# A change to a kernel

A Trainium2 kernel in raw Bass. Each change is traced through the code before it is run; then its result is given, and at the end why.

## The inputs

From the reference program:

~~~python
kernel_name = 'mk_conv_attn_hybrid_d4_conv_nchw512_r4_86b449'
~~~

The reference program's inputs, by name, type and shape:

~~~text
x: float32 [16, 128, 32, 32]
L0_conv_conv_w: float32 [128, 8, 3, 3]
L0_conv_bn1_gamma: float32 [128]
L0_conv_bn1_beta: float32 [128]
L0_conv_bn2_gamma: float32 [128]
L0_conv_bn2_beta: float32 [128]
L0_conv_prelu_a: float32 [128]
L1_conv_w_qkv: float32 [384, 128]
L1_conv_w_dw: float32 [384, 1, 5, 5]
L1_conv_w_pw: float32 [48, 8, 8]
L1_conv_w_proj: float32 [128, 256]
L1_conv_bn_gamma: float32 [128]
L1_conv_bn_beta: float32 [128]
L2_attn_wq_s: float32 [128, 128]
L2_attn_wk_s: float32 [128, 128]
L2_attn_wv_r: float32 [128, 32]
L2_attn_wq_r: float32 [128, 128]
L2_attn_wk_ret: float32 [16, 16]
L2_attn_w_out: float32 [128, 128]
L2_ffn_router_w: float32 [11, 128]
L2_ffn_W1: float32 [6, 128, 341]
L2_ffn_b1: float32 [6, 341]
L2_ffn_W2: float32 [6, 341, 128]
L2_ffn_b2: float32 [6, 128]
L3_attn_Wq: float32 [128, 4096]
L3_attn_bq: float32 [4096]
L3_attn_Wk: float32 [128, 1024]
L3_attn_bk: float32 [1024]
L3_attn_Wv: float32 [128, 1024]
L3_attn_bv: float32 [1024]
L3_attn_Wo: float32 [1024, 128]
L3_attn_bo: float32 [128]
L3_ffn_gate_w: float32 [1, 128, 8]
L3_ffn_experts: float32 [8, 128, 128]
~~~

## The kernel

This version passes the check below. Parts that the changes do not touch are left out, as marked.

~~~python
from contextlib import ExitStack
import concourse.bass as bass
from concourse import mybir
F32 = mybir.dt.float32
BF16 = mybir.dt.bfloat16
ALU = mybir.AluOpType
ACT = mybir.ActivationFunctionType
AX = mybir.AxisListType
C = 128
B = 16
HW = 32
N = HW * HW
T = B * N
CH = 512
NCH = T // CH
EPS = 1e-5
class Chain:
    def __init__(self, eng, sem, base=0):
        self.eng, self.sem, self.base, self.n = eng, sem, base, 0
# ... lines 20 to 33 left out
    def sb(self, name, shape, dt=F32):
        return self.ctx.enter_context(self.nc.sbuf_tensor(f"{self.tag}_{name}", shape, dt))
    def ps(self, name, shape, dt=F32):
        return self.ctx.enter_context(self.nc.psum_tensor(f"{self.tag}_{name}", shape, dt))
    def sem(self, name):
        self.sems.append(self.nc.alloc_semaphore(f"{self.tag}_{name}"))
        return self.sems[-1]
# ... lines 41 to 54 left out
        s = m.sem("step")
# ... lines 56 to 69 left out
def rsqrt_eps(g, step, K, out, var, eps):
    n = out.shape[-1]
    step(g.tensor_scalar(out, var, float(eps), None, ALU.add))
    step(g.tensor_tensor(out, out, K["neghalf"][:, 0:n], ALU.pow))
def phase_conv(nc, K, D, X):
# ... lines 75 to 78 left out
    with Mem(nc, "conv") as m:
        Y = m.sb("Y", [C, T])
        stats = K["stats"]
        mv = m.sb("mv", [C, B, 2])
        gmask = m.sb("gmask", [C, C])
        sm = m.sb("small", [C, 20, B])
# ... lines 85 to 103 left out
        mask_ready = m.sem("mask_ready")
        img_ready = m.sem("img_ready")
# ... lines 106 to 126 stand in the diff
                    g.dma_start(par[:, i:i + 1], col(D["L0_conv_" + name])).then_inc(par_in, 16)
                g.dma_start(wrow[:, :], D["conv_w"]).then_inc(par_in, 16)
# ... lines 129 to 138 left out
                rsqrt_eps(g, step, K, RG, VG, EPS)
# ... lines 140 to 147 left out
                rsqrt_eps(g, step, K, S2, V2, EPS)
                g.sem_inc(s2_ready, 1)
            @block.tensor
            def _(pe):
# ... lines 152 to 157 left out
                with pe.Fori(0, B // 2) as i:
                    for u in range(2):
                        pe.wait_ge(img_ready, 2 * i + u + 1)
                        for h in range(2):
                            pe.wait_ge(acc_saved, 4 * i + 2 * u + h - 1 + 2)
# ... lines 163 to 169 left out
            def _(v):
# ... lines 171 to 193 left out
                step(v.tensor_scalar(C0, C0, -1.0, None, ALU.mult))
# ... lines 195 to 198 left out
                step(v.tensor_mul(RV, RG, RG))
# ... lines 200 to 206 left out
                step(v.tensor_scalar(A1, RG, S1, None, ALU.mult))
                step(v.tensor_scalar(BB1, C0, M1, S1, ALU.subtract, ALU.mult))
                step(v.tensor_scalar(BB1, BB1, B1v, None, ALU.add))
# ... lines 210 to 224 left out
                step(v.tensor_reduce(SW, wrow[:, :], AX.X, ALU.add, apply_absolute_value=True))
# ... lines 226 to 228 left out
                with v.Fori(0, NCH // 2) as i:
                    for h in range(2):
                        v.wait_ge(acc_saved, 2 * i + h + 1 + 2)
                        v.bn_stats(stats[:, bass.ds(2 * i + h, 1), :],
                                   Y[:, bass.ds((2 * i + h) * CH, CH)]).then_inc(stat_done, 1)
                v.wait_ge(stat_done, NCH)
                step(v.bn_aggr(csum[:, :], stats[:, :, :]))
# ... lines 236 to 238 left out
                v.wait_ge(s2_ready, 1)
                step(v.tensor_mul(S2, S2, SW))
# ... lines 241 to 262 stand in the diff
                a.activation(wtap[:, :, :], wtap[:, :, :], ACT.Sign).then_inc(act, 1)
                a.wait_ge(coef1_ready, 1)
                a.wait_ge(border_ready, 2)
                a.sem_inc(acc_saved, 2)
                def signs(b, u):
                    a.activation(img[u][:, 1:HW + 1, 1:HW + 1],
                                 X[:, bass.ds(b * N, N)].rearrange("c (y x) -> c y x", x=HW), ACT.Sign,
                                 bias=sm[:, 9, bass.ds(b, 1)], scale=sm[:, 8, bass.ds(b, 1)]).then_inc(img_ready, 1)
                def save(b, h):
                    a.wait_ge(acc_ready, 2 * b + h + 1)
                    a.copy(Y[:, bass.ds(b * N + h * CH, CH)], acc[h][:, :]).then_inc(acc_saved, 1)
                signs(0, 0)
                signs(1, 1)
                with a.Fori(0, B // 2 - 1) as i:
                    for u in range(2):
                        save(2 * i + u, 0)
                        save(2 * i + u, 1)
                        signs(2 * i + u + 2, u)
# ... lines 281 to 307 stand in the diff
PATTERN = ((0, 0), (0, 1), (0, 2), (0, 3))
# ... lines 309 to 319 left out
def tap_weights(w_dw):
# ... lines 321 to 325 left out
    for g, (gy, gx) in enumerate(PLACES):
        for t, (py, px) in enumerate(PATTERN):
            y, x = gy + py, gx + px
            if 0 <= y < 5 and 0 <= x < 5 and (y, x) not in seen:
                seen.add((y, x))
                out[t, :, :, :, g] = w[:, :, :, y, x].transpose(2, 0, 1)
    for s, (y, x) in enumerate(SINGLES):
        seen.add((y, x))
# ... lines 334 to 336 left out
def wait_if(eng, sem, value):
    if not isinstance(value, int) or value > 0:
        eng.wait_ge(sem, value)
def over_batches(eng, batch):
    batch(0, 0, 0)
    batch(1, 1, 0)
    with eng.Fori(1, B // 2 - 1) as i:
        for u in range(2):
            batch(2 * i + u, u, 0)
    batch(B - 2, 0, 0)
    batch(B - 1, 1, 1)
# ... lines 348 to 350 left out
        23: [("vk", "base")]}
# ... lines 352 to 358 stand in the diff
    for g in range(TAP_SLOTS):
        yield g, [s for s in SLOT.get(g, ()) if not (last if "base" in s else first)]
def phase_linatt(nc, K, D, X):
    with Mem(nc, "la") as m:
# ... lines 363 to 368 left out
        dwq = m.sb("dwq", [C, N])
# ... lines 370 to 376 left out
        agg = m.sb("agg", [C, 2, N])
        q_base = [m.sb(f"qb{u}", [C, N]) for u in range(2)]
        q_agg = m.sb("qa", [C, N])
# ... lines 380 to 384 left out
        rec = m.sb("rec", [C, CH])
# ... lines 386 to 391 stand in the diff
        tp = [bank[:, :].rearrange("p (r c) -> p r c", c=C) for bank in rb]
        nb = [m.ps(f"nb{u}", [C, CH]) for u in range(2)]
# ... lines 394 to 399 stand in the diff
        rep_in = {p: m.sem(f"rep_in{p}") for p in (1, 2)}
# ... lines 401 to 407 left out
        y_out = [m.sem("y_out0"), m.sem("y_out1")]
# ... lines 409 to 416 left out
        def acc_project(b):
            return 12 * b - 6 if not isinstance(b, int) or b else 0
        def acc_aggregate(b, last):
            return 12 * b + (6 if last else 12)
        def tp_base(b):
            return 10 * b - 4 if not isinstance(b, int) or b else 0
        def tp_aggregate(b, last):
            return 10 * b + (6 if last else 12)
        def vk_base(b):
# ... lines 426 to 434 stand in the diff
                sp.dma_start(dwt[:, :, :, :], D["w_taps"]).then_inc(w_in, 16)
                sp.dma_start(taps[:, :], D["w_qtaps"]).then_inc(w_in, 16)
                def replicate(b, u):
                    for p in (1, 2):
                        sp.wait_ge(acc_saved, 12 * b + 2 * p if not isinstance(b, int) or b else 2 * p + 2)
                        for j in range(4):
# ... lines 441 to 447 stand in the diff
                g.memset(pad[0][:, :, :], 0.0).then_inc(pad_zero, 1)
# ... lines 449 to 461 left out
                g.sem_inc(const_ready, 1)
                with g.Fori(0, B) as b:
                    for h in range(2):
                        g.wait_ge(y_saved, 2 * b + h + 1)
                        g.dma_start(D["proj"][:, bass.ds(b * N + h * CH, CH)], y[h][:, :]).then_inc(y_out[h], 16)
                g.wait_ge(y_out[0], 16 * B)
                g.wait_ge(y_out[1], 16 * B)
# ... lines 469 to 478 stand in the diff
                        if c == 3 and isinstance(b, int) and b == 1:
                            pe.wait_ge(vk_saved, 1)
                        pe.matmul(acc[(c + 2) % 4][:, :], wqkv[:, p, :], X[:, bass.ds(b * N + h * CH, CH)],
# ... lines 482 to 485 left out
                def four_taps(b, n, c, g, last):
                    p, h = c // 2 + 1, c % 2
                    if g == 0 and c < 2:
                        if h == 0:
                            pe.wait_ge(rep_in[1], 256 * b + 256)
                        wait_if(pe, acc_saved, n if last else n + c - 3)
                    if g == NF - 1 and c == 1:
                        pe.wait_ge(rep_in[2], 256 * b + 256)
                        wait_if(pe, acc_saved, n)
                        if not isinstance(b, int) or b:
# ... lines 496 to 521 left out
                def queries(b, n, last):
                    pe.wait_ge(tap_done, TAPS * b + TAPS)
                    wait_if(pe, y_saved, 2 * b)
                    for h in range(2):
                        pe.wait_ge(acc_saved, n + 1 + h)
# ... lines 527 to 530 left out
                def work(step, b, u, last, n_acc):
                    kind = step[0]
                    base = "base" in step
                    if kind == "tp":
# ... lines 535 to 537 left out
                        if c == 0:
                            pe.wait_ge(acc_saved, (acc_project(b) if base else acc_aggregate(b, last)) + 6)
# ... lines 540 to 548 left out
                    elif kind == "vk":
                        tiles = 9 if base else 8
                        n = tp_base(b) if base else tp_aggregate(b, last)
                        pe.wait_ge(acc_saved, n_acc + 2 if base else n_acc)
# ... lines 553 to 557 left out
                    elif kind == "den":
                        pe.wait_ge(vk_saved, vk_aggregate(b, last) + 1)
                        pe.wait_ge(acc_saved, n_acc)
# ... lines 561 to 566 left out
                    elif kind == "nr":
                        h = step[1]
                        pe.wait_ge(rec_ready, b + 1)
                        if h == 0:
                            pe.wait_ge(tp_saved, tp_aggregate(b, True) + 4 if last or isinstance(b, int) and b == B - 2
# ... lines 572 to 585 left out
                    else:
                        h = step[1]
                        pe.wait_ge(o_ready, 4 * b + 2 * h + 2)
                        pe.wait_ge(acc_saved, n_acc + 1)
                        if h == 1:
                            pe.wait_ge(y_saved, 2 * b + 1)
                        pe.matmul(yp[:, :], wproj[:, 0, :], o[0][:, :], start=True, stop=False)
                        pe.matmul(yp[:, :], wproj[:, 1, :], o[1][:, :], start=False, stop=True).then_inc(y_mm, 1)
# ... lines 594 to 599 stand in the diff
                    n = acc_aggregate(b, last)
                    for i, steps in slot_work(isinstance(b, int) and b == 0, last):
                        taps_at(b, n, i, last)
                        for step in steps:
                            work(step, b + 1 if "base" in step else b - 1, 1 - u, False, n)
                    queries(b, n, last)
                over_batches(pe, batch)
                for step in OUTPUTS:
                    work(step, B - 1, 1, True, acc_aggregate(B - 1, True) + 4)
# ... lines 609 to 614 stand in the diff
                step(v.tensor_tensor(pwt[:, :, :, :].rearrange("p a j c -> p (a j) c"),
                                     pwt[:, :, :, :].rearrange("p a j c -> p (a j) c"),
# ... lines 617 to 622 left out
                v.sem_inc(wagg_ready, 1)
                step(v.memset(densel[:, :, :], 0.0))
# ... lines 625 to 630 stand in the diff
                    if kind == "vk":
                        w, s = (u, 0) if base else (2, 1)
# ... lines 633 to 639 left out
                    elif kind == "den":
                        v.wait_ge(den_ready, b + 1)
                        v.tensor_scalar(rec[:, :], dp[:, :], EPS_ATT, None, ALU.add).then_inc(den_read, 1)
# ... lines 643 to 651 left out
                def tap(b, u, t):
# ... lines 653 to 657 left out
                    else:
                        v.wait_ge(tap_done, TAPS * b + t)
                        v.scalar_tensor_tensor(out, image, taps[:, t:t + 1], out, ALU.mult, ALU.add).then_inc(tap_done, 1)
                def statistics(b):
                    for h in range(2):
                        v.wait_ge(y_saved, 2 * b + h + 1)
                        v.bn_stats(stats[:, bass.ds(2 * b + h, 1), :], y[h][:, :]).then_inc(y_stat, 1)
                for step in BASE_STEPS:
                    work(step, 0, 0, False)
                def batch(b, u, last):
                    first = isinstance(b, int) and b == 0
                    t = 0
                    for i, steps in slot_work(first, last):
                        for t in range(t, t + TAPS_AT.get(i, 0)):
                            tap(b, u, t)
# ... lines 673 to 678 stand in the diff
                for step in OUTPUTS:
                    work(step, B - 1, 1, True)
# ... lines 681 to 686 stand in the diff
                    for c in range(6):
                        p, h = divmod(c, 2)
                        if h == 0 and (not isinstance(b, int) or b >= 2):
# ... lines 690 to 695 left out
                        a.copy(interior(u, p, 16 * h, 16), acc[(c + 2) % 4][:, :].rearrange("c (y x) -> c y x", x=HW)).then_inc(acc_saved, 1)
                def chunk(b, c, last):
# ... lines 698 to 700 left out
                    if part == 2:
                        a.activation(q_agg[:, cols], acc[h][:, :], ACT.Relu).then_inc(acc_saved, 1)
                    else:
                        if h == 0:
                            wait_if(a, tp_ready, tp_aggregate(b - 1, False) + 2 * part + 2 if not isinstance(b, int) or b else 0)
                        a.copy(agg[:, part, cols], acc[c][:, :]).then_inc(acc_saved, 1)
                def work(step, b, last):
                    if step[0] == "tp":
# ... lines 709 to 714 left out
                        if p == 1:
                            a.activation(kT[:, lo:hi, :], tp[c % 2][:, 0:hi - lo, :], ACT.Relu).then_inc(tp_saved, 1)
# ... lines 717 to 724 left out
                    elif step[0] == "y":
# ... lines 726 to 728 left out
                        wait_if(a, y_out[h], 16 * b)
# ... lines 730 to 733 left out
                def batch(b, u, last):
                    if not last:
                        project(b + 1, 1 - u)
                    for i, steps in slot_work(isinstance(b, int) and b == 0, last):
                        for c in DRAIN_AT.get(i, ()):
# ... lines 739 to 744 stand in the diff
                for step in OUTPUTS:
                    work(step, B - 1, True)
def phase_linatt_norm(nc, K, D, X):
    with Mem(nc, "lan") as m:
        y = [m.sb(f"y{u}", [C, 2 * N]) for u in range(2)]
# ... lines 750 to 755 left out
        lin_ready, sum_ready = m.sem("lin_ready"), m.sem("sum_ready")
        pool, vec = m.sem("pool"), m.sem("vec")
        W = 2 * N
        NT = T // W
        with nc.Block() as block:
            @block.sync
            def _(sp):
                def load(k, u):
                    sp.dma_start(y[u][:, :], D["proj"][:, bass.ds(k * W, W)]).then_inc(y_in[u], 16)
                load(0, 0)
                load(1, 1)
                with sp.Fori(1, NT // 2) as i:
                    for u in range(2):
                        sp.wait_ge(sum_ready, 2 * i + u - 1)
# ... lines 770 to 779 left out
            def _(v):
                step = Chain(v, vec)
                step(v.bn_aggr(mv[:, :], K["stats"][:, :, :]))
# ... lines 783 to 789 left out
                with v.Fori(0, NT // 2) as i:
                    for u in range(2):
                        v.wait_ge(lin_ready, 2 * i + u + 1)
                        xb = X[:, bass.ds((2 * i + u) * W, W)]
                        v.tensor_add(xb, xb, y[u][:, :]).then_inc(sum_ready, 1)
            @block.scalar
            def _(a):
                a.wait_ge(coef_ready, 1)
                with a.Fori(0, NT // 2) as i:
                    for u in range(2):
                        a.wait_ge(y_in[u], 16 * i + 16)
                        a.activation(y[u][:, :], y[u][:, :], ACT.Identity, bias=T0, scale=S).then_inc(lin_ready, 1)
def over(eng, total, step, r=2, peel=1):
# ... lines 803 to 811 left out
class LayerNorm:
    def __init__(self, m, K, X, r=2):
        self.K, self.X, self.r = K, X, r
# ... lines 815 to 824 left out
    def sync(self, sp, n, u):
        wait_if(sp, self.front_ready, n - self.r + 1)
        sp.dma_start(self.xs[u][:, :], self.X[:, bass.ds(n * CH, CH)]).then_inc(self.staged[u], 16)
# ... lines 828 to 850 left out
    def gpsimd(self, g, n, u):
        g.wait_ge(self.mv_ready, n + 1)
        wait_if(g, self.xt_ready, n - self.r + 1)
        rstd, shift = self.ab[u][:, 0, :], self.ab[u][:, 1, :]
        g.tensor_tensor(rstd, self.mv[u][:, :, 1], self.K["eps"][:, :], ALU.add).then_inc(self.gp, 1)
# ... lines 856 to 858 left out
        g.tensor_tensor(shift, self.mv[u][:, :, 0], rstd, ALU.mult).then_inc(self.gp, 1)
        g.wait_ge(self.gp, 3 * n + 3)
        g.tensor_tensor(shift, shift, self.K["negone"][:, :], ALU.mult).then_inc(self.ab_ready, 1)
    def scalar(self, a, n, u, used=None):
# ... lines 863 to 866 left out
        for r in range(4):
            last = a.activation(self.xt[u][:, r, :], self.front[u][:, r, :], ACT.Identity,
                                bias=self.ab[u][:, 1, r:r + 1], scale=self.ab[u][:, 0, r:r + 1])
# ... lines 870 to 882 left out
def phase_attn_prep(nc, K, D, X):
    R = 4
    with Mem(nc, "ap") as m:
# ... lines 886 to 903 left out
        with nc.Block() as block:
            @block.sync
            def _(sp):
# ... lines 907 to 909 left out
                def store(k, w, last):
# ... lines 911 to 914 left out
                    sp.dma_start(D["u"][:, bass.ds(4 * k, 4), :], us[w][:, :, :]).then_inc(u_out[w], 16)
                over(sp, NCH, store, R)
                for w in range(R):
                    sp.wait_ge(z_out[w], 16 * NCH // R)
                    sp.wait_ge(u_out[w], 16 * NCH // R)
# ... lines 920 to 930 left out
                def step(n, w, last):
                    ln.gpsimd(g, n, w % 2)
                    if not isinstance(n, int) or n > 1:
                        lows(n - 2, (w - 2) % R)
# ... lines 935 to 943 left out
                def step(n, u, last):
                    ln.tensor_back(pe, n, u)
                    if ahead(n):
                        ln.tensor_front(pe, n + 2, u)
                    pe.wait_ge(ln.saved, n + 1)
                    for z, w in enumerate((wq, wk)):
                        wait_if(pe, left1, 2 * n - 1 + z)
                        pe.matmul(pz[z][:, :], w[:, :], xc[u][:, :], start=True, stop=True).then_inc(z_ready, 1)
                    for h in range(2):
                        wait_if(pe, uv_saved, 2 * n - 1 + h)
                        for r in range(2):
                            k = 2 * h + r
                            done = pe.matmul(puv[h][:, r, :], xc[u][:, k * C:(k + 1) * C], wuv[:, :], start=True, stop=True)
                        done.then_inc(uv_ready, 1)
# ... lines 958 to 969 left out
                def step(n, w, last):
                    u = w % 2
                    wait_if(v, uv_ready, 2 * n - 2)
                    ln.vector_save(v, n, xc[u][:, :])
                    if not isinstance(n, int) or n > 0:
                        results(n - 1, (w - 1) % R)
                    if ahead(n):
                        ln.vector_stats(v, n + 2, u)
# ... lines 978 to 992 left out
            def _(a):
                def step(n, w, last):
                    if not isinstance(n, int) or n > 0:
                        mids(n - 1, (w - 1) % R)
                    if not last:
                        ln.scalar(a, n + 1, (w + 1) % 2)
                    if ahead(n, 3):
                        ln.sync(a, n + 3, (w + 1) % 2)
                    for z in range(2):
                        a.wait_ge(z_ready, 2 * n + z + 1)
                        wait_if(a, z_out[w], 16 // R * (n - w))
                        a.activation(part[w][:, z, 0, :], pz[z][:, :], ACT.Copy, scale=SCALE if z == 0 else 1.0).then_inc(high, 1)
# ... lines 1005 to 1025 left out
SUM_AT = (30, 14)
# ... lines 1027 to 1050 left out
def phase_attn(nc, K, D, X):
# ... lines 1052 to 1056 left out
    with Mem(nc, "at") as m:
# ... lines 1058 to 1061 left out
        sums = m.sb("sums", [C, 4, CH])
# ... lines 1063 to 1078 left out
        w_in, const_ready = m.sem("w_in"), m.sem("const_ready")
# ... lines 1080 to 1097 left out
        def side_at(b, what, last=False):
# ... lines 1099 to 1121 left out
        with nc.Block() as block:
            @block.sync
            def _(sp):
# ... lines 1125 to 1136 left out
                def values_of(b, u):
                    sp.dma_start(rvt[u][:, :, :], D["u"][:, bass.ds(8 * b, 8), C:C + RVW]).then_inc(rv_in[u], 16)
                def search_of(b, h):
                    sp.dma_start(ub[h][:, :, :], D["u"][:, bass.ds(8 * b + 4 * h, 4), 0:C]).then_inc(u_in[h], 16)
# ... lines 1141 to 1170 left out
            def _(g):
                for u in range(2):
                    g.memset(ko[u][KQ:KM, :, :], 1.0).then_inc(const_ready, 1)
                def pair(b, i):
# ... lines 1175 to 1177 left out
                    g.tensor_tensor(pairs[i % 2][:, :, :], P[a][:, :, :], P[a + 1][:, :, :], ALU.add).then_inc(pair_done, 1)
                def retrieve(b, h, part, tokens):
# ... lines 1180 to 1199 left out
                    elif part == 3:
                        g.wait_ge(e_ready, 2 * b + h + 1)
                        g.tensor_tensor(sm1[:, :], sim[:, :, 0], sim[:, :, 1], ALU.add).then_inc(esum_ready, 1)
# ... lines 1203 to 1230 left out
            def _(pe):
                pe.wait_ge(w_in, 16)
                pe.wait_ge(const_ready, 2)
                def fill(w, b, u, free, bank):
                    wait_if(pe, side_saved, free)
                    kind = w[0]
                    if kind == "max":
                        s, rest = divmod(w[1], 16)
# ... lines 1239 to 1260 left out
                def score(b, u, k, i):
                    g, j = divmod(k, 8)
                    half, quad = divmod(g, 2)
# ... lines 1264 to 1319 left out
            def _(v):
                def drain(w, b, u, at, bank):
# ... lines 1322 to 1356 left out
                    else:
                        xb = X[:, bass.ds((b - 1) * N + w[1] * CH, CH)]
# ... lines 1359 to 1383 left out
            def _(a):
# ... lines 1385 to 1393 left out
                def save(b, g, what):
                    half, quad = divmod(g, 2)
# ... lines 1396 to 1429 left out
def phase_norm(nc, K, X, Y, tag, tokens=None):
# ... lines 1431 to 1443 left out
                def step(n, u, last):
                    if tokens is None:
                        ln.scalar(a, n, u)
                        return
                    wait_if(a, tok_out[u], 16 // R * (n - u))
                    ln.scalar(a, n, u)
                    a.wait_ge(ln.xt_ready, n + 1)
                    a.dma_start(tokens[bass.ds(n * CH, CH), :].rearrange("(r p) c -> p r c", p=C), ln.xt[u][:, :, :])\
                     .then_inc(tok_out[u], 16)
# ... lines 1453 to 1458 left out
                def step(n, u, last):
                    ln.tensor_back(pe, n, u)
                    if ahead(n, R):
                        ln.tensor_front(pe, n + R, u)
# ... lines 1463 to 1467 left out
                def step(n, u, last):
                    ln.vector_save(v, n, Y[:, bass.ds(n * CH, CH)])
                    if ahead(n, R):
                        ln.vector_stats(v, n + R, u)
# ... lines 1472 to 1477 left out
FT = 16
# ... lines 1479 to 1575 left out
def phase_ffn(nc, K, D, X, Y, wcol, b2w):
    R = 4
    LEAD = 2
    with Mem(nc, "ff") as m:
# ... lines 1580 to 1589 left out
        with nc.Block() as block:
# ... lines 1591 to 1596 left out
            def _(pe):
                pe.wait_ge(w_in, 48)
                def up(b, j):
                    wait_if(pe, h_ready, ITEMS * b + j - R + 1)
                    half, f = divmod(j, FT)
                    pe.matmul(ph[j % R][:, :], w1[:, f, :], Y[:, bass.ds(b * N + half * CH, CH)],
                              start=True, stop=True).then_inc(h_mm, 1)
                def batch(b, u, last):
                    pe.wait_ge(w2_ready, b + 1)
                    for j in range(ITEMS):
                        half, f = divmod(j, FT)
                        if j + LEAD < ITEMS:
                            up(b, j + LEAD)
                        elif not last:
                            up(b + 1, j + LEAD - ITEMS)
                        if f == 0:
                            wait_if(pe, x_ready, 2 * b + half - 1)
                        pe.wait_ge(h_ready, ITEMS * b + j + 1)
                        done = pe.matmul(po[half][:, :], w2s[u][:, f, :], hs[j % R][:, :],
                                         start=(f == 0), stop=(f == FT - 1)).then_inc(h_used, 1)
# ... lines 1617 to 1620 left out
            def _(a):
                a.wait_ge(w_in, 48)
                def batch(b, u, last):
                    for j in range(ITEMS):
                        a.wait_ge(h_mm, ITEMS * b + j + 1)
                        wait_if(a, h_used, ITEMS * b + j - R + 1)
                        a.activation(hs[j % R][:, :], ph[j % R][:, :], ACT.Gelu,
                                     bias=b1[:, j % FT:j % FT + 1]).then_inc(h_ready, 1)
                over_batches(a, batch)
            @block.vector
            def _(v):
                v.wait_ge(w_in, 48)
                def scale(b, u):
# ... lines 1634 to 1636 left out
                def batch(b, u, last):
                    for half in range(2):
                        v.wait_ge(h_used, ITEMS * b + FT * (half + 1))
                        xb = X[:, bass.ds(b * N + half * CH, CH)]
                        v.scalar_tensor_tensor(xb, po[half][:, :], b2w[:, bass.ds(b, 1)], xb, ALU.add, ALU.add)\
                         .then_inc(x_ready, 1)
                        if half == 0 and not last:
                            scale(b + 1, 1 - u)
# ... lines 1645 to 1648 left out
def phase_gqa(nc, K, D, X, Y):
    GH = G8 * H4
    TL = N // C
    with Mem(nc, "gq") as m:
# ... lines 1653 to 1670 left out
        bias = [m.sb(f"bias{u}", [C, 1]) for u in range(2)]
# ... lines 1672 to 1685 left out
        with nc.Block() as block:
            @block.sync
            def _(sp):
# ... lines 1689 to 1692 left out
                def step(b, u, last):
                    wait_if(sp, s_mm, b - 1)
                    sp.dma_start(ys[u][:, :], Y[:, bass.ds(b * N, N)]).then_inc(y_in[u], 16)
                over(sp, B, step)
            @block.tensor
            def _(pe):
# ... lines 1699 to 1723 left out
                def sums(b):
                    pe.wait_ge(w_ready, b + 1)
                    pe.matmul(pws[:, :, :], K["ones"][:, :], sc[:, :, :], start=True, stop=True).then_inc(ws_mm, 1)
# ... lines 1727 to 1729 left out
                def step(b, u, last):
                    if not isinstance(b, int) or b + 2 < B:
                        scores(b + 2, u)
                    pe.wait_ge(a_ready, b + 1)
                    for h in range(2):
                        wait_if(pe, x_ready, 2 * b - 1 + h)
                        pe.matmul(po[h][:, :], A[u][:, :], Y[:, bass.ds(b * N + h * CH, CH)], start=True, stop=True).then_inc(o_mm, 1)
                    if not last:
                        sums(b + 1)
                over(pe, B, step)
            @block.scalar
            def _(a):
                with a.Fori(0, B) as b:
                    a.wait_ge(sub_ready2, b + 1)
                    a.activation(sc[:, :, :], sc[:, :, :], ACT.Exp, scale=C ** -0.5).then_inc(e_ready, 1)
            @block.vector
            def _(v):
# ... lines 1747 to 1802 left out
                def step(b, u, last):
                    st = Chain(v, dstep, NW * b + FIRST)
                    if not last:
                        below_max(b + 1, st)
                    mixing(b, u, st)
                    if not last:
                        weights(b + 1, st)
                        assert st.n == NW
                    for h in range(2):
                        v.wait_ge(o_mm, 2 * b + h + 1)
                        xb = X[:, bass.ds(b * N + h * CH, CH)]
                        v.scalar_tensor_tensor(xb, po[h][:, :], bias[u][:, :], xb, ALU.add, ALU.add).then_inc(x_ready, 1)
# ... lines 1815 to 1820 left out
def phase_route(nc, K, D, Y, ids, places, ws):
    with Mem(nc, "sk") as m:
# ... lines 1823 to 1843 left out
        before = m.sb("before", [C, E8, NT])
# ... lines 1845 to 1857 left out
        g_in, const_ready, pool = m.sem("g_in"), m.sem("const_ready"), m.sem("pool")
# ... lines 1859 to 1873 left out
        with nc.Block() as block:
            @block.sync
            def _(sp):
                sp.wait_ge(const_ready, 1)
                for j in range(4):
                    sp.dma_start(gw[:, j, 32 * j:32 * j + E8], D["gate_w"]).then_inc(g_in, 16)
                sp.wait_ge(const_ready, 2)
# ... lines 1881 to 1885 left out
            def _(g):
                step = Chain(g, pool)
                step(g.memset(gw[:, :, :], 0.0))
                g.sem_inc(const_ready, 1)
# ... lines 1890 to 1897 left out
                g.sem_inc(const_ready, 1)
            @block.tensor
            def _(pe):
                pe.wait_ge(g_in, 64)
                pe.wait_ge(const_ready, 2)
                def step(n, u, last):
                    wait_if(pe, g_copied, n - 1)
                    for j in range(4):
                        done = pe.matmul(pp[u][:, :, :].rearrange("p t e -> p (t e)"), gw[:, j, :],
                                         Y[:, bass.ds((4 * n + j) * CH, CH)], start=(j == 0), stop=(j == 3))
                    done.then_inc(g_mm, 1)
                    if not isinstance(n, int) or n:
                        tokens(n - 1, 1 - u)
# ... lines 1911 to 1950 left out
                def step(n, u, last):
                    a.wait_ge(g_mm, n + 1)
                    wait_if(a, g_tp, n - 1)
                    a.copy(gT[u][:, :], pp[u][:, :, :].rearrange("p t e -> p (t e)")).then_inc(g_copied, 1)
# ... lines 1955 to 2056 left out
def phase_experts(nc, K, D, X, ids, places, ws):
    TI = N // C
    with Mem(nc, "ex") as m:
# ... lines 2060 to 2072 left out
        with nc.Block() as block:
            @block.gpsimd
            def _(g):
# ... lines 2076 to 2078 left out
                for e in range(E8):
# ... lines 2080 to 2082 left out
                    g.indirect_dma_start(D["res"], bass.IndirectOffsetOnAxis(ap=places[:, e:e + 1], axis=0), give[:, e, :], None,
                                         compute_op=ALU.add).then_inc(added, 16)
# ... lines 2085 to 2088 left out
                def step(b, u, last):
                    wait_if(sp, x_mm, 2 * b - 6)
                    sp.dma_start(rows[u][:, :, :], D["res"].rearrange("(p t) c -> p t c", p=C)[:, bass.ds(b * TI, TI), :])\
                      .then_inc(rows_in[u], 16)
# ... lines 2093 to 2104 left out
                def step(b, u, last):
                    pe.wait_ge(rows_in[u], 4 * (b - u) + 16)
                    for h in range(2):
                        wait_if(pe, x_ready, 2 * b + h - 3)
                        for r in range(4):
                            done = pe.transpose(px[u % 2][h][:, r, :], rows[u][:, 4 * h + r, :], K["ident"][:, :])
                        done.then_inc(x_mm, 1)
                over(pe, B, step, 4)
            @block.vector
            def _(v):
# ... lines 2115 to 2120 left out
                def step(b, u, last):
                    for h in range(2):
                        v.wait_ge(x_mm, 2 * b + h + 1)
                        xb = X[:, bass.ds(b * N + h * CH, CH)]
                        v.tensor_tensor(xb, xb, px[u][h][:, :, :].rearrange("p r c -> p (r c)"), ALU.add).then_inc(x_ready, 1)
                over(v, B, step)
            @block.scalar
            def _(a):
                def step(b, u, last):
                    a.wait_ge(x_ready, 2 * b + 2)
                    a.dma_start(D["out"][bass.ds(b, 1)].rearrange("o c n -> c (o n)"), X[:, bass.ds(b * N, N)]).then_inc(out[u], 16)
# ... lines 2132 to 2134 left out
def build(nc, D):
    with ExitStack() as ctx:
        def sb(name, shape, dt=F32):
            return ctx.enter_context(nc.sbuf_tensor(name, shape, dt))
# ... lines 2139 to 2146 stand in the diff
        D["res"] = nc.dram_tensor("res", [T, C], F32).ap()
        D["u"] = nc.dram_tensor("u", [C, T // C, C + RVW], F32).ap()
# ... lines 2149 to 2154 left out
        with Mem(nc, "ffn") as m:
            Y = m.sb("Y", [C, T])
            wcol, b2w = m.sb("wcol", [C, FT, B]), m.sb("b2w", [C, B])
            phase_norm(nc, K, X, Y, "n2")
            phase_router(nc, K, D, Y, wcol, b2w)
            phase_ffn(nc, K, D, X, Y, wcol, b2w)
        with Mem(nc, "gqa") as m:
            Y = m.sb("Y", [C, T])
            phase_norm(nc, K, X, Y, "n3")
            phase_gqa(nc, K, D, X, Y)
        with Mem(nc, "moe") as m:
            Y = m.sb("Y", [C, T])
            ids, places = (m.sb(x, [C, E8], mybir.dt.int32) for x in ("ids", "places"))
            ws = m.sb("ws", [C, E8])
            phase_norm(nc, K, X, Y, "n4", D["tokens"])
            phase_route(nc, K, D, Y, ids, places, ws)
            phase_experts(nc, K, D, X, ids, places, ws)
def layout(inputs):
# ... lines 2173 to 2175 left out
    out = {"x": x["x"].reshape(B, C, N),
# ... lines 2177 to 2190 left out
    out["wq_rT"] = x["L2_attn_wq_r"].T
    out["wk_retT"] = np.tile(x["L2_attn_wk_ret"].T, (8, 8))
# ... lines 2193 to 2216 left out
    arrays, D = {}, {}
    for name, a in data.items():
        arrays[f"in_{name}_dram"] = a
        D[name] = nc.dram_tensor(f"in_{name}_dram", a.shape, mybir.dt.from_np(a.dtype), kind="ExternalInput").ap()
# ... lines 2221 to 2224 left out
~~~

## The check

Each version is built for the chip and then run in the instruction-level simulator with its race detector on. The run must end, and the outputs must be finite and agree with the reference within bounds. A version can fail by a data race, a semaphore race, a deadlock, NaN or inf, wrong values, a read of memory that it has not written, or a refusal by the build. The simulator fills memory that was never written with NaN and refuses most reads of bytes that still belong to an earlier tile.

## Change 1, to the kernel above

~~~diff
--- before.py
+++ after.py
@@ -106,21 +106,23 @@
         acc_ready, stat_done, acc_saved = m.sem("acc_ready"), m.sem("stat_done"), m.sem("acc_saved")
         wsig_ready = m.sem("wsig_ready")
         border_ready = m.sem("border_ready")
-        coef2_ready = m.sem("coef2_ready")
-        lin_ready, sum_ready, negpart_ready = m.sem("lin_ready"), m.sem("sum_ready"), m.sem("negpart_ready")
-        res_ready = m.sem("res_ready")
-        negpart = [m.sb(f"negpart{u}", [C, N]) for u in range(2)]
+        y_out = m.sem("y_out")
         G1, B1v, G2, B2v, PA = (par[:, i:i + 1] for i in range(5))
         MEAN, VAR = mv[:, :, 0], mv[:, :, 1]
         MG, VG, DEV, T0, RG, RDEV, RV, C0, A1, BB1, T2, T1 = (sm[:, i, :] for i in range(12))
         M1, V1, S1, MC, VC, S2, SW, WM, WV, WR, V2, T2C, TC, ONEMA = (cv[:, i:i + 1] for i in range(14))
         csum = m.sb("csum", [C, 2])
+        resid = K["resid"]
         with nc.Block() as block:
             @block.sync
             def _(sp):
                 for q in range(4):
                     sp.dma_start(X[:, q * 4 * N:(q + 1) * 4 * N].rearrange("c (b n) -> c b n", n=N),
                                  D["x"][4 * q:4 * q + 4].rearrange("b c n -> c b n")).then_inc(x_in[q], 16)
+                with sp.Fori(0, B) as b:
+                    sp.wait_ge(acc_saved, 2 * b + 4)
+                    sp.dma_start(D["conv"][:, bass.ds(b * N, N)], Y[:, bass.ds(b * N, N)]).then_inc(y_out, 16)
+                sp.wait_ge(y_out, 16 * B)
             @block.gpsimd
             def _(g):
                 for i, name in enumerate(("bn1_gamma", "bn1_beta", "bn2_gamma", "bn2_beta", "prelu_a")):
@@ -241,22 +243,10 @@
                 step(v.tensor_mul(S2, S2, G2))
                 step(v.tensor_mul(TC, csum[:, 0:1], S2))
                 step(v.tensor_sub(T2C, B2v, TC))
-                step(v.tensor_scalar(ONEMA, PA, -1.0, 1.0, ALU.mult, ALU.add))
-                step(v.tensor_scalar(T2, C0, T2C, None, ALU.add))
-                v.sem_inc(coef2_ready, 1)
-                with v.Fori(0, B // 2) as i:
-                    for u in range(2):
-                        b = 2 * i + u
-                        xb, yb = X[:, bass.ds(b * N, N)], Y[:, bass.ds(b * N, N)]
-                        v.wait_ge(lin_ready, b + 1)
-                        v.scalar_tensor_tensor(yb, xb, sm[:, 4, bass.ds(b, 1)], yb, ALU.mult, ALU.add)\
-                         .then_inc(sum_ready, 1)
-                        v.wait_ge(sum_ready, 2 * b + 1)
-                        v.tensor_add(xb, xb, yb).then_inc(sum_ready, 1)
-                        v.wait_ge(sum_ready, 2 * b + 2)
-                        v.wait_ge(negpart_ready, b + 1)
-                        v.scalar_tensor_tensor(xb, negpart[u][:, :], ONEMA, xb, ALU.mult, ALU.add)\
-                         .then_inc(res_ready, 1)
+                step(v.tensor_scalar(resid[:, 2 * B:2 * B + 1], PA, -1.0, 1.0, ALU.mult, ALU.add))
+                step(v.tensor_copy(resid[:, 2 * B + 1:2 * B + 2], S2))
+                step(v.tensor_scalar(resid[:, B:2 * B], C0, T2C, None, ALU.add))
+                step(v.tensor_copy(resid[:, 0:B], RG))
             @block.scalar
             def _(a):
                 a.wait_ge(par_in, 7 * 16)
@@ -281,27 +271,6 @@
                 for b in (B - 2, B - 1):
                     save(b, 0)
                     save(b, 1)
-                a.wait_ge(coef2_ready, 1)
-                def affine(b):
-                    yb = Y[:, bass.ds(b * N, N)]
-                    a.activation(yb, yb, ACT.Identity, bias=sm[:, 10, bass.ds(b, 1)], scale=S2).then_inc(lin_ready, 1)
-                def negative_part(b, u):
-                    a.wait_ge(sum_ready, 2 * b + 1)
-                    a.activation(negpart[u][:, :], Y[:, bass.ds(b * N, N)], ACT.Relu, scale=-1.0)\
-                     .then_inc(negpart_ready, 1)
-                affine(0)
-                affine(1)
-                for b in (0, 1):
-                    negative_part(b, b)
-                    affine(b + 2)
-                with a.Fori(1, B // 2 - 1) as i:
-                    for u in range(2):
-                        a.wait_ge(res_ready, 2 * i + u - 1)
-                        negative_part(2 * i + u, u)
-                        affine(2 * i + u + 2)
-                for b in (B - 2, B - 1):
-                    a.wait_ge(res_ready, b - 1)
-                    negative_part(b, b % 2)
 HD = 8
 PARTS = 3
 SIDE = 36
@@ -352,7 +321,8 @@
 BASE_STEPS = [s for g in sorted(SLOT) for s in SLOT[g] if "base" in s]
 OUTPUTS = [s for g in sorted(SLOT) for s in SLOT[g] if "base" not in s]
 TAPS = 25
-TAPS_AT = {4: 12, 6: 1, 12: 5, 17: 6, 21: 1}
+TAPS_AT = {4: 12, 6: 1, 12: 5, 17: 4, 19: 2, 21: 1}
+LINEAR_AT, SUM_AT, REST_AT = 7, 18, 20
 DRAIN_AT = {FIRST_SINGLE + len(SINGLES) - 1: (0, 1), TAP_SLOTS - NF - 1: (2,), TAP_SLOTS - 1: (3,)}
 assert sum(TAPS_AT.values()) == TAPS
 def slot_work(first, last):
@@ -386,6 +356,9 @@
         recs = [m.sb(f"recs{u}", [C, CH]) for u in range(2)]
         o = [m.sb(f"o{u}", [C, CH]) for u in range(2)]
         y = [m.sb(f"y{u}", [C, CH]) for u in range(2)]
+        res = [m.sb(f"res{h}", [C, CH]) for h in range(2)]
+        resid = K["resid"]
+        shift = m.sb("shift", [C, 1])
         stats = K["stats"]
         acc = [m.ps(f"acc{u}", [C, CH]) for u in range(4)]
         rb = [m.ps(f"rb{u}", [C, CH]) for u in range(2)]
@@ -394,6 +367,9 @@
         vkp = {"agg": acc[3], "base": acc[1]}
         dp, yp = acc[2], acc[0]
         w_in = m.sem("w_in")
+        res_in = [m.sem(f"res_in{h}") for h in range(2)]
+        shift_ready, linear, summed, negative, x_final = (
+            m.sem(x) for x in ("shift_ready", "linear", "summed", "negative", "x_final"))
         pool, vec = m.sem("pool"), m.sem("vec")
         const_ready, pad_zero, wagg_ready = m.sem("const_ready"), m.sem("pad_zero"), m.sem("wagg_ready")
         acc_ready, acc_saved = m.sem("acc_ready"), m.sem("acc_saved")
@@ -426,9 +402,16 @@
             return 2 * b - 1 if not isinstance(b, int) or b else 0
         def vk_aggregate(b, last):
             return 2 * b + (1 if last else 2)
+        def unfinished(b):
+            return not isinstance(b, int) or b + 2 < B
         with nc.Block() as block:
             @block.sync
             def _(sp):
+                def residual(b):
+                    for h in range(2):
+                        wait_if(sp, x_final, 2 * b + h - 1)
+                        sp.dma_start(res[h][:, :], D["conv"][:, bass.ds(b * N + h * CH, CH)]).then_inc(res_in[h], 16)
+                residual(0)
                 sp.dma_start(wqkv[:, :, :], D["w_qkvT"]).then_inc(w_in, 16)
                 sp.dma_start(wproj[:, :, :], D["w_projT"]).then_inc(w_in, 16)
                 sp.dma_start(pwt[:, :, :, :], D["w_pwT"]).then_inc(w_in, 16)
@@ -441,7 +424,12 @@
                             for t in range(4):
                                 sp.dma_start(rep[32 * t:32 * t + 32, p - 1, j, :],
                                              pad[u][32 * j:32 * j + 32, p, SHIFTS[t]:SHIFTS[t] + REP]).then_inc(rep_in[p], 16)
-                over_batches(sp, lambda b, u, last: replicate(b, u))
+                def batch(b, u, last):
+                    replicate(b, u)
+                    if unfinished(b):
+                        residual(b + 2)
+                residual(1)
+                over_batches(sp, batch)
             @block.gpsimd
             def _(g):
                 step = Chain(g, pool)
@@ -469,10 +457,9 @@
             @block.tensor
             def _(pe):
                 pe.wait_ge(w_in, 80)
-                pe.wait_ge(wagg_ready, 1)
-                pe.wait_ge(const_ready, 1)
                 def project(b):
                     n = acc_project(b)
+                    pe.wait_ge(x_final, 2 * b + 2)
                     for c in range(6):
                         p, h = divmod(c, 2)
                         wait_if(pe, acc_saved, n + c - 3)
@@ -594,6 +581,8 @@
                 project(0)
                 for step in BASE_STEPS:
                     work(step, 0, 0, False, 4)
+                pe.wait_ge(wagg_ready, 1)
+                pe.wait_ge(const_ready, 1)
                 def batch(b, u, last):
                     if not last:
                         project(b + 1)
@@ -609,6 +598,26 @@
             @block.vector
             def _(v):
                 step = Chain(v, vec)
+                def half(b, h):
+                    return X[:, bass.ds(b * N + h * CH, CH)]
+                def sums(b):
+                    for h in range(2):
+                        v.wait_ge(linear, 2 * b + h + 1)
+                        v.scalar_tensor_tensor(res[h][:, :], half(b, h), resid[:, bass.ds(b, 1)], res[h][:, :], ALU.mult, ALU.add)\
+                         .then_inc(summed, 1)
+                    for h in range(2):
+                        v.wait_ge(summed, 4 * b + h + 1)
+                        v.tensor_tensor(half(b, h), half(b, h), res[h][:, :], ALU.add).then_inc(summed, 1)
+                def rest(b):
+                    for h in range(2):
+                        v.wait_ge(negative, 2 * b + h + 1)
+                        v.scalar_tensor_tensor(half(b, h), res[h][:, :], resid[:, 2 * B:2 * B + 1], half(b, h), ALU.mult, ALU.add)\
+                         .then_inc(x_final, 1)
+                    if not isinstance(b, int) or b + 1 < B:
+                        v.tensor_copy(shift[:, :], resid[:, bass.ds(B + b + 1, 1)]).then_inc(shift_ready, 1)
+                v.tensor_copy(shift[:, :], resid[:, B:B + 1]).then_inc(shift_ready, 1)
+                sums(0)
+                rest(0)
                 v.wait_ge(w_in, 80)
                 step(v.reduce_sum(mask32[:, :], K["mask8"][:, :].rearrange("p (t c) -> p c t", t=4), AX.X))
                 step(v.tensor_tensor(wpq[:, :], pwt[:, 0, :, :].rearrange("p j c -> p (j c)"), K["mask8"][:, :], ALU.mult))
@@ -625,6 +634,8 @@
                 for s in range(2):
                     step(v.tensor_copy(densel[:, s, 16 * s:16 * s + 16], K["mask8"][:, 0:C:HD]))
                 v.wait_ge(const_ready, 1)
+                sums(1)
+                rest(1)
                 def work(step, b, u, last):
                     kind = step[0]
                     base = "base" in step
@@ -673,6 +684,10 @@
                         t += i in TAPS_AT
                         for step in steps:
                             work(step, b + 1 if "base" in step else b - 1, 1 - u, False)
+                        if i == SUM_AT and unfinished(b):
+                            sums(b + 2)
+                        if i == REST_AT and unfinished(b):
+                            rest(b + 2)
                     if not first:
                         statistics(b - 1)
                 over_batches(v, batch)
@@ -681,6 +696,19 @@
                 statistics(B - 1)
             @block.scalar
             def _(a):
+                def lines(b):
+                    a.wait_ge(shift_ready, b + 1)
+                    for h in range(2):
+                        a.wait_ge(res_in[h], 16 * b + 16)
+                        a.activation(res[h][:, :], res[h][:, :], ACT.Identity, bias=shift[:, :],
+                                     scale=resid[:, 2 * B + 1:2 * B + 2]).then_inc(linear, 1)
+                def negatives(b):
+                    for h in range(2):
+                        a.wait_ge(summed, 4 * b + h + 3)
+                        a.activation(res[h][:, :], res[h][:, :], ACT.Relu, scale=-1.0).then_inc(negative, 1)
+                for b in range(2):
+                    lines(b)
+                    negatives(b)
                 a.wait_ge(pad_zero, 2)
                 def project(b, u):
                     n = acc_project(b)
@@ -739,6 +767,10 @@
                             chunk(b, c, last)
                         for step in steps:
                             work(step, b + 1 if "base" in step else b - 1, False)
+                        if i == LINEAR_AT and unfinished(b):
+                            lines(b + 2)
+                        if i == REST_AT and unfinished(b):
+                            negatives(b + 2)
                     for c in (4, 5):
                         chunk(b, c, last)
                 over_batches(a, batch)
@@ -2139,8 +2171,9 @@
         K = {"ident": sb("ident", [C, C]), "ones": sb("ones", [C, C]),
              "neghalf": sb("neghalf", [C, C]), "mask8": sb("mask8", [C, C]),
              "eps": sb("eps", [C, 4]), "negone": sb("negone", [C, 4]),
-             "stats": sb("bnstats", [C, NCH, 6])}
+             "stats": sb("bnstats", [C, NCH, 6]), "resid": sb("resid", [C, 2 * B + 2])}
         X = sb("X", [C, T])
+        D["conv"] = nc.dram_tensor("conv", [C, T], F32).ap()
         D["proj"] = nc.dram_tensor("proj", [C, T], F32).ap()
         D["qk"] = nc.dram_tensor("qk", [2, 3, C, T], BF16).ap()
         D["tokens"] = nc.dram_tensor("tokens", [T, C], F32).ap()
~~~

### Trace

1. Inventory of the diff, in order.
 - Conv: `negpart`, `coef2_ready`, `lin_ready`, `sum_ready`, `negpart_ready` and `res_ready` go. `y_out` arrives, and sync streams `Y` to the DRAM tensor `conv`.
 - Conv vector: the residual loop is replaced by four writes into `K["resid"]` [C, 34].
 - Conv scalar: `affine` and `negative_part` go.
 - Module level: `TAPS_AT` is split at 17/19, and `LINEAR_AT, SUM_AT, REST_AT = 7, 18, 20` is added.
 - Linatt: `res` (two of [C, CH]), `shift`, `res_in`, `shift_ready`, `linear`, `summed`, `negative`, `x_final`.
 - Linatt sync: `residual`. PE: an `x_final` wait in `project`, with the `wagg_ready` and `const_ready` waits moved later.
 - Linatt vector: `sums`, `rest`. Scalar: `lines`, `negatives`. Both are hooked into the slot loops.
 - Build: `resid` in K, `D["conv"]`.

2. Conv store. Does `sp.wait_ge(acc_saved, 2 * b + 4)` cover both halves of batch b? `a.sem_inc(acc_saved, 2)` comes first, then each `save` adds one. After batch 0 the value is 4, after batch 7 it is 18, after batch 15 it is 34; the waits are 4, 18 and 34. `Y` is written only by `save` in the printed lines, and `bn_stats` only reads it. The stores share `y_out`. The Trainium skill's DMA page warns that partial counts on a shared semaphore say nothing about which DMA landed. The only wait is the full total `16 * B`, so that warning is met.

3. `resid` contents. Unpacking `sm` gives RG index 4, C0 index 7, T2 index 10, matching the removed `sm[:, 4, ...]` and `sm[:, 10, ...]`. Columns 0..15 hold RG, 16..31 hold C0+T2C, 32 holds 1−PA, 33 holds S2. All 34 columns are written before the block ends, and they serve as fp32 [C, 1] scalars. That layout is complete.

4. Arithmetic in linatt. `lines` gives conv·S2+T2; `sums` adds X·RG, then adds the result into X; `negatives` gives relu(−res); `rest` adds (1−PA) times that. This is the removed formula term by term.

5. Reuse of `res[h]`. `residual(b)` waits `x_final` 2b+h−1. For b=0 that is −1 and 0, skipped; for b=1 it is 1 and 2, the two `rest(0)` increments; for b=15 it is 29 and 30, from `rest(14)`. `negatives` waits `summed` 4b+h+3, which is the X addition of half h, so the overwrite in place follows the last read. `rest` then follows through `negative`. Inside `sums`, the read-after-write on one engine is covered by `v.wait_ge(summed, 4 * b + h + 1)`.

6. `shift`. `rest(b)` rewrites it after `sums(b)` waited for `linear` 2b+2, so both readers are done. A symbolic b=15 would read column 32, which exists in the 34-column tensor. No overrun arises.

7. The moved PE waits. Could base steps of batch 0 use gpsimd constants too early? Base "tp" waits `acc_saved` 6 from scalar `project(0)`. Scalar first passes `negatives(1)`, which waits `summed` 7, produced in vector `sums(1)` after `v.wait_ge(const_ready, 1)` and after `wagg_ready` was raised. The order is therefore carried through scalar. `project(0)` itself reads `wqkv`, under `w_in` 80 (five DMAs of 16), and X, under `x_final` 2.

8. Prelude progress. Scalar runs lines(0), negatives(0), lines(1), negatives(1); vector runs sums(0), rest(0), weights, sums(1), rest(1); sync issues residual(0), the weights, then residual(1) after `x_final` 1 and 2. At the end `linear`=4, `summed`=8, `negative`=4, `x_final`=4, `shift_ready`=3. None of it needs PE.

9. `TAPS_AT` adds to 12+1+5+4+2+1 = 25, so the assert holds. Slots 7, 18 and 20 lie below TAP_SLOTS, since work sits at slot 23.

10. Slot hooks in batch 0. Scalar: `if i == LINEAR_AT and unfinished(b): lines(b + 2)`, then `if i == REST_AT ...: negatives(b + 2)`. Vector: `if i == SUM_AT and unfinished(b): sums(b + 2)`, then `rest(b + 2)` at `REST_AT`. What values do these names hold when `phase_linatt` runs? They are module globals, read at call time. Further down, at module level before `phase_attn`, the kernel has `SUM_AT = (30, 14)`. The whole module executes before `build` calls a phase, so this later assignment replaces 18. No local `SUM_AT` is printed in `phase_linatt`.

11. Consequence. In the vector loop `i` is an integer from `range(TAP_SLOTS)`, and `i == (30, 14)` is False for every slot and raises nothing. `sums(2)` up to `sums(15)` are never emitted. `LINEAR_AT` and `REST_AT` show no later assignment in the printed lines and stay 7 and 20.

12. Run of batch 0 with that. `residual(2)` waits `x_final` 3 and 4, which are met, so `res` is loaded. Scalar slot 7: `lines(2)` waits `shift_ready` 3, met, and `linear` reaches 6. Scalar slot 20: `negatives(2)` waits `summed` ≥ 4·2+0+3 = 11. The only increments of `summed` are in `sums`, called for 0 and 1 only, so the value stays 8. Vector slot 20: `rest(2)` waits `negative` ≥ 5, which stays 4.

13. Could anything release them? Scalar stops, so its later chunks of batch 0 are not saved. Vector stops before taps 21, so `tap_done` never reaches 25 and `queries(0)` on PE stops. `project(2)` would need `x_final` 6 against 4. Sync's `residual(3)` needs `x_final` 5. Nobody else raises `summed`; the stall is permanent.

14. Does another failure come first? Storage falls by 8 KiB in conv and grows by about 4 KiB in linatt; that total cannot be formed from printed lines. New operands are fp32 SBUF tensors on vector and scalar, which are legal, and the DMAs have SBUF or DRAM ends only. No race was found in steps 2 to 8.

15. Weighing. The handshake counts themselves are consistent, but the name `SUM_AT` is overwritten, so one of its parties is missing from batch 0 onward. That is certain on every schedule. The forecast is a hang in the linear-attention phase, with scalar waiting for `summed` 11 at 8 and vector waiting for `negative` 5 at 4.

Verdict before the run: it deadlocks (chance of passing: 3 in 100).

### Result

The version deadlocked.

~~~text
DeadlockException: Deadlock detected!
simulate(): machine quiescent with 59 timeline(s) still parked — deadlock:
  core 0 I-1217: parked on SemWait { wait: SyncWait { sync_type: semaphore, id: 119, ant_name: Some("la_tp_saved"), wait_mode: sem_ge_imm, wait_value: Some(12), wait_reg: None }, receive_overhead_ns: 29 }
  core 0 I-25321: parked on SemWait { wait: SyncWait { sync_type: semaphore, id: 131, ant_name: Some("la_y_saved"), wait_mode: sem_ge_reg, wait_value: None, wait_reg: Some("Pool_tmp_947") }, receive_overhead_ns: 8 }
  core 0 I-3056: parked on SemWait { wait: SyncWait { sync_type: semaphore, id: 106, ant_name: Some("la_negative"), wait_mode: sem_ge_imm, wait_value: Some(5), wait_reg: None }, receive_overhead_ns: 7 }
[cut]
~~~

## Trying a fix

Trace steps 10 to 12 found this fault. The cut message shows `la_negative` parked at 5, the wait of `rest(2)`; the skipped `sums(2)` comes from `SUM_AT = (30, 14)`. The slot number needs a name of its own, because `phase_attn` keeps the old one.

~~~diff
--- before.py
+++ after.py
@@ -323,5 +323,5 @@
 TAPS = 25
 TAPS_AT = {4: 12, 6: 1, 12: 5, 17: 4, 19: 2, 21: 1}
-LINEAR_AT, SUM_AT, REST_AT = 7, 18, 20
+LINEAR_AT, RES_SUM_AT, REST_AT = 7, 18, 20
 DRAIN_AT = {FIRST_SINGLE + len(SINGLES) - 1: (0, 1), TAP_SLOTS - NF - 1: (2,), TAP_SLOTS - 1: (3,)}
 assert sum(TAPS_AT.values()) == TAPS
@@ -685,5 +685,5 @@
                         for step in steps:
                             work(step, b + 1 if "base" in step else b - 1, 1 - u, False)
-                        if i == SUM_AT and unfinished(b):
+                        if i == RES_SUM_AT and unfinished(b):
                             sums(b + 2)
                         if i == REST_AT and unfinished(b):
~~~

Vector now emits `sums(b + 2)` at slot 18, so `summed` reaches 10 after the two products of `sums(2)` and 12 after its additions. That meets the waits for 11 and 12 in `negatives(2)`, and `negative` then reaches 5 and 6. Storage and counts do not change. The risk is a slot order in left-out lines or a race in later batches that the hang hid; the printed waits form no cycle, so a pass is likely. Chance of passing: 88 in 100.

The patched version passed the check.

The run confirms the forecast in the simulator; the patched version was not run on a chip. The patch cures the fault: the vector queue now emits the missing sums, with the waits for `linear` and `summed` that `sums` contains; no other wait is added and none is removed. It gives up no overlap and no part of the change. `LINEAR_AT` and `REST_AT` remain plain module globals; the printed lines show no second assignment of either, so no other place needs mending. "Storage and counts do not change" holds for the values that the waits ask for, since more waits and more increments of `summed` are emitted.

## Why change 1 failed

Python looks up a module global when the function runs, so the last assignment made before the call decides. That rule is Python's; the order of the two assignments comes from the code. Before the change, the printed lines of `phase_linatt` read no such name, and the residual stood in a loop of `phase_conv` with no slot test. A chip, not run, would hang as well: the Trainium skill's page on debugging hangs names unsatisfiable semaphore waits as a cause.

The trace in hindsight. Steps 10 to 12 decided it, and they hold. Recounted, `tap_done` stops at 12+1+5+4+2 = 24 of 25, as step 13 implies. Step 13 puts PE's stop at `queries(0)`, but the message shows a parked wait for `la_tp_saved` 12. That fits the base "vk" step of slot 23, which PE reaches before `queries(0)`; the wait's own line is left out, so this place is inferred. The permanent stall stands either way.

Step 9 infers a bound on `TAP_SLOTS` from slot 23, its value being left out. Step 14 could not form the space total; the program was built and simulated, so the build did not refuse it. The patched version, which keeps the same handshake, settles the doubts of steps 2 to 8 for the simulator only. The trace named no second fault, and the run showed none.

To carry over. When a change adds module-level schedule constants, search the whole file for other assignments of each name, since functions called later read the last one. Then check that every slot test can be true, so that each wait's producer is really emitted.
